# Conditioned transformer block: attention, gated feed-forward and final layer normalisation

A Trainium2 kernel in Tile, and a series of changes to it. Each change is traced through the code, then its result is given.

The kernel runs eight batches through a step loop of 32 units per batch. Each of the first 256 steps emits one `score_unit` and up to two `max_unit` calls on the tensor engine; then come any `values` matmuls and whatever `plan` registered for that step. Queries and keys, split into a high and a low part, are copied by DMA into four `qk2` buffers; `max_rows` adds the negated maxima as extra contraction rows, so that the score matmul subtracts them before `AF.Exp`. Matmul results share seven `bank` slots in PSUM, while attention sums have a separate one-slot pool. Tile orders reads and writes of a tile by their order in the code and makes a new tile wait for a released slot of its tag.

## The inputs

The reference program's inputs, by name, type and shape:

~~~text
x: float32 [8, 512, 256]
cond_256: float32 [8, 64]
L0_cond_attn_gamma_w: float32 [256, 64]
L0_cond_attn_beta_w: float32 [256, 64]
L0_cond_W_q: float32 [256, 256]
L0_cond_W_k: float32 [256, 256]
L0_cond_W_v: float32 [256, 256]
L0_cond_W_o: float32 [256, 256]
L0_cond_attn_alpha_w: float32 [256, 64]
L0_cond_ffn_gamma_w: float32 [256, 64]
L0_cond_ffn_beta_w: float32 [256, 64]
L0_cond_gate_w: float32 [1024, 256]
L0_cond_hidden_w: float32 [1024, 256]
L0_cond_out_w: float32 [256, 1024]
L0_cond_out_b: float32 [256]
L0_cond_ffn_alpha_w: float32 [256, 64]
L1_cond_weight: float32 [256]
L1_cond_bias: float32 [256]
L1_cond_lin_w: float32 [256, 64]
L1_cond_lin_b: float32 [256]
~~~

## The kernel

This version passes the check below.

~~~python
from contextlib import ExitStack
import numpy as np
import concourse.bacc as bacc
import concourse.bass as bass
import concourse.tile as tile
from concourse import mybir
from concourse._compat import with_exitstack
from concourse.bass_utils import run_bass_kernel_spmd
from concourse.masks import make_identity
F32 = mybir.dt.float32
F32R = mybir.dt.float32r
I32 = mybir.dt.int32
AF = mybir.ActivationFunctionType
ALU = mybir.AluOpType
AX = mybir.AxisListType
PSUM = bass.MemoryType.PSUM
P = 128
B, L, D = 8, 512, 256
H, DH = 16, 16
DP = 32
VB = 2 * DH + 2
DT = 64
DHID = 4 * D
NC = L // P
NCC = D // P
NF = DHID // P
NCH = 2 * B
L2 = L // 2
HS, KQ = 64, 59
EPS_RMS = 1e-6
EPS_LN = 1e-5
SCALE = 0.25
LEAD = 14
HTB = 4
EB = 5
@with_exitstack
def block_kernel(ctx: ExitStack, tc: tile.TileContext, a: dict, out: bass.AP):
    nc = tc.nc
    const = ctx.enter_context(tc.tile_pool(name="const", bufs=1))
    work = ctx.enter_context(tc.tile_pool(name="work", bufs=1))
    small = ctx.enter_context(tc.tile_pool(name="small", bufs=3))
    psum = ctx.enter_context(tc.tile_pool(name="psum", bufs=7, space=PSUM))
    avp = ctx.enter_context(tc.tile_pool(name="avp", bufs=1, space=PSUM))
    def bank(name):
        return psum.tile([P, L], F32, tag="bank", name=name)
    def raw_tile(shape, name):
        return work.tile(shape, F32, tag="hT", name=name, bufs=HTB)
    xn_of, x1_of = {}, {}
    rows_dma = []
    def load(dst, src):
        if rows_dma:
            with tc.issue_after(rows_dma[-1]):
                nc.sync.dma_start(out=dst, in_=src)
        else:
            nc.sync.dma_start(out=dst, in_=src)
    def load_xn(b):
        xn_of[b] = work.tile([P, NC, D], F32, tag="xn", name=f"xn{b}")
        load(xn_of[b], a["x"][b].rearrange("(p c) d -> p c d", c=NC))
    def load_x1(b):
        x1_of[b] = work.tile([P, NC, D], F32, tag="x1", name=f"x1_{b}", bufs=2)
        load(x1_of[b], a["x"][b].rearrange("(p c) d -> p c d", c=NC))
    load_xn(0)
    tT = const.tile([DT + 1, B], F32, name="tT")
    load(tT, a["tT"])
    conda = work.tile([DT + 1, 4 * D], F32, tag="e", name="conda", bufs=EB)
    load(conda, a["condw"][:, : 4 * D])
    condw = const.tile([DT + 1, 3 * D], F32, name="condw")
    wraw = {}
    def load_weight(n):
        wraw[n] = raw_tile([P, NCC, D], f"raw_{n}")
        load(wraw[n], a[n].rearrange("(c p) e -> p c e", p=P))
    for n in ("wq", "wk", "wv"):
        load_weight(n)
    gbT = const.tile([P, 4 * NCC, B], F32, name="gbT")
    NB = 4
    qk2 = [const.tile([P, 2, 2, L], F32R, name=f"qk2_{i}") for i in range(NB)]
    ident = const.tile([P, P], F32, name="ident")
    make_identity(nc, ident)
    for i, t in enumerate(qk2):
        engine = nc.vector if i < 2 else nc.gpsimd
        engine.memset(t[:, 0].bitcast(F32), 0.0)
        engine.memset(t[:, 1].bitcast(F32), 1.0)
    identr = const.tile([P, P], F32R, name="identr")
    nc.vector.tensor_copy(identr, ident)
    vaug = [const.tile([P, NC * H // 2 * VB + 1], F32, name=f"vaug{i}") for i in range(2)]
    for t in vaug:
        nc.gpsimd.memset(t, 1.0)
    def split(hi, lo, src, hi_engine, lo_engine):
        if hi_engine is nc.scalar:
            nc.scalar.copy(hi, src)
        else:
            hi_engine.tensor_copy(hi, src)
        lo_engine.tensor_tensor(lo, src, hi.bitcast(F32), ALU.subtract)
    def products(out, pairs):
        n = len(pairs)
        for i, (lh, ll, rh, rl) in enumerate(pairs):
            nc.tensor.matmul(out, lhsT=lh, rhs=rh, start=(i == 0), stop=False)
            nc.tensor.matmul(out, lhsT=lh, rhs=rl, start=False, stop=False)
            nc.tensor.matmul(out, lhsT=ll, rhs=rh, start=False, stop=(i == n - 1))
    def rsqrt(v, n, tag, engine):
        y = small.tile([P, n], I32, tag=f"y{tag}", name=f"y{tag}")
        t = small.tile([P, n], F32, tag=f"t{tag}", name=f"t{tag}")
        yf = y.bitcast(F32)
        nc.vector.tensor_scalar(y, v.bitcast(I32), -0.5, float(0x5F3759DF), ALU.mult, ALU.add)
        for _ in range(3):
            if engine is nc.vector:
                nc.vector.scalar_tensor_tensor(t, v, -0.5, yf, ALU.mult, ALU.mult)
                nc.vector.tensor_tensor(t, t, yf, ALU.mult)
                nc.vector.scalar_tensor_tensor(yf, t, 1.5, yf, ALU.add, ALU.mult)
            else:
                engine.tensor_tensor(t, v, yf, ALU.mult)
                engine.tensor_tensor(t, t, yf, ALU.mult)
                engine.tensor_scalar(t, t, -0.5, 1.5, ALU.mult, ALU.add)
                engine.tensor_tensor(yf, yf, t, ALU.mult)
        return yf
    def normed(dst, src, n, tag, engine):
        ss = small.tile([P, n], F32, tag=f"ss{tag}", name="ss")
        for c in range(n):
            sq = work.tile([P, D], F32, tag="sq", name="sq", bufs=1)
            nc.scalar.activation(sq, src[:, c, :], AF.Square, accum_out=ss[:, c : c + 1])
        v = small.tile([P, n], F32, tag=f"ms{tag}", name="ms")
        nc.vector.tensor_scalar(v, ss, 1.0 / D, EPS_RMS, ALU.mult, ALU.add)
        r = rsqrt(v, n, tag, engine)
        for c in range(n):
            nc.vector.tensor_scalar(dst[:, c, :], src[:, c, :], r[:, c : c + 1], None, ALU.mult)
    def transposed(xs, hi, lo, b, gb0, name, lo_engine):
        ps = bank(f"ps_t{name}").rearrange("p (k l) -> p k l", k=NCC)
        for cc in range(NCC):
            for c in range(2):
                nc.tensor.transpose(
                    ps[:, cc, c * P : (c + 1) * P], xs[:, c, cc * P : (cc + 1) * P], ident
                )
        for cc in range(NCC):
            gamma = gbT[:, gb0 + cc, b : b + 1]
            beta = gbT[:, gb0 + NCC + cc, b : b + 1]
            xf = work.tile([P, L2], F32, tag="xf", name="xf", bufs=2)
            nc.scalar.activation(xf, ps[:, cc], AF.Identity, bias=beta, scale=gamma)
            split(hi[:, cc], lo[:, cc], xf, nc.vector, lo_engine)
    def condition_rows(ps, b, blocks):
        t = work.tile([DT + 1, P], F32, tag="trep", name=f"trep{b}", bufs=2)
        nc.gpsimd.tensor_copy(t, tT[:, b : b + 1].broadcast_to([DT + 1, P]))
        for k, i in enumerate(blocks):
            nc.tensor.matmul(
                ps[:, k * D : (k + 1) * D],
                lhsT=t,
                rhs=condw[:, i * D : (i + 1) * D],
                start=True,
                stop=True,
            )
    w2p = {}
    def weight_parts(n, hi_engine, lo_engine):
        w2p[n] = tuple(const.tile([P, NCC, D], F32R, name=f"{n}_{i}") for i in "hl")
        split(*w2p[n], wraw.pop(n), hi_engine, lo_engine)
    def conditions():
        ps = bank("ps_gb")
        for i in range(4 * NCC):
            nc.tensor.matmul(
                ps[:, i * B : (i + 1) * B],
                lhsT=conda[:, i * P : (i + 1) * P],
                rhs=tT,
                start=True,
                stop=True,
            )
        nc.scalar.copy(gbT.rearrange("p i b -> p (i b)"), ps[:, : 4 * NCC * B])
    xT_of, stage, al_of = {}, {}, {}
    def parts_tile(name):
        return work.tile([P, 2, NCC, L], F32R, tag="T", name=name)
    def prep_norm(b):
        normed(xn_of[b], xn_of[b], NC, "a", nc.vector if b == 0 else nc.gpsimd)
    def prep_transpose(b, half):
        if half == 0:
            xT_of[b] = parts_tile(f"xT{b}")
        t = xT_of[b][:, :, :, half * L2 : (half + 1) * L2]
        xs = xn_of[b][:, 2 * half : 2 * half + 2]
        engine = nc.vector if b == 0 else nc.gpsimd
        transposed(xs, t[:, 0], t[:, 1], b, 0, f"a{b}_{half}", engine)
    qk_ps = {}
    def prep_qk(n, i, l0=0, l1=L):
        b, c = divmod(n, 2)
        x = xT_of[b]
        wh, wl = w2p[("wq", "wk")[i]]
        if l0 == 0:
            qk_ps[n, i] = bank(f"ps_qk{n}_{i}")
        ps = qk_ps[n, i][:, l0:l1]
        products(
            ps,
            [
                (
                    wh[:, cc, c * P : (c + 1) * P],
                    wl[:, cc, c * P : (c + 1) * P],
                    x[:, 0, cc, l0:l1],
                    x[:, 1, cc, l0:l1],
                )
                for cc in range(NCC)
            ],
        )
        if i == 0 and l0 == 0:
            stage[n] = work.tile([P, 4, L], F32R, tag="qks", name=f"qks{n}")
        t = stage[n][:, :, l0:l1]
        split(t[:, 1 + i], t[:, 3 * i], ps, nc.scalar, nc.vector)
    def qk_rows(g, us=(0, 1)):
        n, gp = divmod(g, 2)
        t = stage[n]
        dst = qk2[g % NB].rearrange("(r f) i u l -> r f i u l", f=4)
        for u in us:
            rows = slice((2 * gp + u) * 2 * DH, (2 * gp + u + 1) * 2 * DH)
            for f, parts in enumerate((t[:, 1:3], t[:, 1::2], t[:, 0::2])):
                d = nc.sync.dma_start(
                    out=dst[:, f, :, u, :].bitcast(F32), in_=parts[rows].bitcast(F32)
                )
        rows_dma.append(d.ins)
    def prep_v(b, half):
        x = xT_of[b]
        wh, wl = w2p["wv"]
        ps = bank(f"ps_v{b}_{half}").rearrange("p (c d) -> p c d", d=D)
        for i in range(2):
            c = slice((2 * half + i) * P, (2 * half + i + 1) * P)
            products(
                ps[:, i, :],
                [
                    (x[:, 0, cc, c], x[:, 1, cc, c], wh[:, cc, :], wl[:, cc, :])
                    for cc in range(NCC)
                ],
            )
        n = NC * H // 2
        dst = vaug[b % 2][:, : n * VB].rearrange("p (g e) -> p g e", e=VB)
        dst = dst[:, half * n // 2 : (half + 1) * n // 2]
        src = ps.rearrange("p c (h j d) -> p (c h) j d", j=2, d=DH)
        for j in range(2):
            nc.scalar.copy(dst[:, :, 3 * j : 3 * j + 2 * DH - 1 : 2], src[:, :, j])
    def prep_alpha(b):
        ps = bank(f"ps_al{b}")
        condition_rows(ps, b, (0,))
        al_of[b] = work.tile([P, D], F32, tag="ala", name=f"ala{b}")
        nc.vector.tensor_copy(al_of[b], ps[:, :D])
    def unit(i):
        g, r = divmod(i, 8)
        return (g, r // 2, r % 2) if g else (g, r % 4, r // 4)
    nmax, nparts = {}, {}
    def max_unit(i):
        g, qc, u = unit(i)
        if i % 8 == 0:
            nmax[g] = small.tile([P, NC, 2, 2], F32, tag="nm", name=f"nm{i}", bufs=2)
        t = qk2[g % NB]
        for j in range(2):
            ps = bank(f"ps_m{i}_{j}")
            rows = slice(j * HS, j * HS + KQ)
            nc.tensor.matmul(
                ps,
                lhsT=t[rows, 0, u, qc * P : (qc + 1) * P],
                rhs=t[rows, 1, u, :],
                start=True,
                stop=True,
            )
            nc.vector.tensor_reduce(
                nmax[g][:, qc, u, j : j + 1], ps, AX.X, ALU.max, negate=True
            )
        if i % 8 == 7 and g > 0:
            max_split(g)
    def max_split(g, us=slice(2)):
        if g not in nparts:
            nparts[g] = small.tile([P, NC, 2, 2, 2], F32R, tag="nhl", name=f"nhl{g}", bufs=2)
        t = nparts[g][:, :, us]
        split(t[..., 0], t[..., 1], nmax[g][:, :, us], nc.vector, nc.vector)
    def max_rows(g, us=(0, 1)):
        t = nparts[g][:, :, us[0] : us[-1] + 1]
        n = 4 * len(us)
        ps = bank(f"ps_mt{g}_{us[0]}").bitcast(F32R)[:n]
        for qc in range(NC):
            nc.tensor.transpose(
                ps[:, qc * P : (qc + 1) * P], t[:, qc].rearrange("p u j t -> p (u j t)"), identr
            )
        m = work.tile([n, L], F32R, tag="mrow", name=f"mrow{g}_{us[0]}")
        nc.scalar.copy(m, ps.bitcast(F32))
        for i in range(2 * len(us)):
            u, j = us[i // 2], i % 2
            r = j * HS + KQ
            d = nc.sync.dma_start(
                out=qk2[g % NB][r : r + 5 : 4, 0, u, :].bitcast(F32),
                in_=m[2 * i : 2 * i + 2].bitcast(F32),
            )
        rows_dma.append(d.ins)
    es = {}
    def score_unit(i):
        g, kc, u = unit(i)
        t = qk2[g % NB]
        e = work.tile([P, 2, L], F32, tag="e", name=f"e{i}", bufs=EB)
        for j in range(2):
            ps = bank(f"ps_s{i}_{j}")
            rows = slice(j * HS, (j + 1) * HS)
            nc.tensor.matmul(
                ps,
                lhsT=t[rows, 1, u, kc * P : (kc + 1) * P],
                rhs=t[rows, 0, u, :],
                start=True,
                stop=True,
            )
            nc.scalar.activation(e[:, j, :], ps, AF.Exp, scale=SCALE)
        es[g, kc, u] = e
    avs, ovs, ods = {}, {}, {}
    def values(g, kc, us=(1, 0)):
        b, i = divmod(g, 4)
        if g not in avs:
            avs[g] = avp.tile([P, L], F32, tag="av", name=f"av{g}")
        for u in us:
            e = es.pop((g, kc, u))
            for j in (1, 0):
                h = 2 * u + j
                v = (kc * H // 2 + 2 * i + u) * VB + 3 * j
                nc.tensor.matmul(
                    avs[g][h * DP : (h + 1) * DP, :],
                    lhsT=vaug[b % 2][:, v : v + DP],
                    rhs=e[:, j, :],
                    start=(kc == 0),
                    stop=(kc == NC - 1),
                )
        if kc < NC - 1 or 1 not in us:
            return
        sb = work.tile([P, L], F32, tag="avsb", name=f"avsb{g}")
        nc.scalar.copy(sb, avs.pop(g))
        c, gp = divmod(i, 2)
        if gp == 0:
            ovs[b, c] = work.tile([P, L], F32, tag="ov", name=f"ov{b}_{c}", bufs=2)
        if i == 0:
            ods[b] = work.tile([H, L], F32, tag="od", name=f"od{b}")
        nc.sync.dma_start(out=ovs[b, c][gp * HS : (gp + 1) * HS, :], in_=sb[0::2, :])
        for j in range(2):
            r = 4 * i + j
            first = (1, DP + 29)[j]
            nc.sync.dma_start(out=ods[b][r : r + 3 : 2, :], in_=sb[first :: 2 * DP, :])
    rhl, rrow, o_of = {}, {}, {}
    def denominators(b):
        od = ods.pop(b)
        ps = bank(f"ps_d{b}")[:, : NC * H]
        for c in range(NC):
            nc.tensor.transpose(
                ps[:, c * H : (c + 1) * H], od[:, c * P : (c + 1) * P], ident[:H, :H]
            )
        r = small.tile([P, NC, H], F32, tag="rec", name="rec", bufs=1)
        nc.vector.reciprocal(r, ps.rearrange("p (c h) -> p c h", h=H))
        t = small.tile([P, NC, 2, H], F32R, tag="rhl", name="rhl", bufs=1)
        split(t[:, :, 0], t[:, :, 1], r, nc.vector, nc.vector)
        rhl[b] = t
    def denominator_rows(b):
        t = rhl.pop(b)
        ps = bank(f"ps_dr{b}").bitcast(F32R)[: 2 * H]
        for c in range(NC):
            nc.tensor.transpose(
                ps[:, c * P : (c + 1) * P], t[:, c].rearrange("p t h -> p (t h)"), identr
            )
        rrow[b] = work.tile([2 * H, L], F32R, tag="rrow", name=f"rrow{b}")
        nc.scalar.copy(rrow[b], ps.bitcast(F32))
    def normalized(b, c):
        if c == 0:
            o_of[b] = parts_tile(f"o{b}")
        ov = ovs.pop((b, c))
        ps = bank(f"ps_n{b}_{c}")
        nc.tensor.matmul(ps, lhsT=selr[:, c, :], rhs=rrow[b], start=True, stop=True)
        nc.vector.tensor_tensor(ov, ov, ps, ALU.mult)
        split(o_of[b][:, 0, c], o_of[b][:, 1, c], ov, nc.scalar, nc.gpsimd)
    def attention_out(b, half):
        o = o_of[b]
        wh, wl = w2p["wo"]
        ps = bank(f"ps_ao{b}_{half}").rearrange("p (c d) -> p c d", d=D)
        for i in range(2):
            c = slice((2 * half + i) * P, (2 * half + i + 1) * P)
            products(
                ps[:, i, :],
                [(o[:, 0, k, c], o[:, 1, k, c], wh[:, k, :], wl[:, k, :]) for k in range(NCC)],
            )
        t = work.tile([P, 2, D], F32, tag="t", name=f"ao{b}_{half}", bufs=2)
        nc.vector.tensor_tensor(
            t, ps, al_of[b].unsqueeze(1).broadcast_to([P, 2, D]), ALU.mult
        )
        two = x1_of[b][:, 2 * half : 2 * half + 2, :]
        nc.gpsimd.tensor_tensor(two, t, two, ALU.add)
    rows = const.tile([P, 2, D], F32, name="rows")
    w2 = const.tile([P, D], F32, name="w2")
    wgh = [const.tile([P, NF, 2, NCC, P], F32R, name=f"wgh_{i}") for i in "hl"]
    wout = [const.tile([P, NF, D], F32R, name=f"wout_{i}") for i in "hl"]
    ob = const.tile([2 * DP, D], F32R, name="ob")
    one2 = const.tile([2 * DP, P], F32R, name="one2")
    selr = const.tile([2 * H, 2, P], F32R, name="selr")
    def load_rows():
        for i, n in enumerate(("weight", "bias")):
            load(rows[:, i, :], a[n].partition_broadcast(P))
        nc.gpsimd.tensor_tensor(w2, rows[:, 0, :], rows[:, 0, :], ALU.mult)
        raw = raw_tile([2 * DP, D], "raw_ob")
        load(raw, a["out_b"].partition_broadcast(2 * DP))
        nc.vector.tensor_copy(ob, raw)
        nc.vector.tensor_tensor(ob[DP:], raw[DP:], ob[DP:].bitcast(F32), ALU.subtract)
        nc.gpsimd.memset(one2.bitcast(F32), 0.0)
        for r in (0, DP):
            nc.gpsimd.memset(one2[r : r + 1].bitcast(F32), 1.0)
        sel = raw_tile([2 * H, 2, P], "sel")
        load(sel, a["sel"])
        nc.gpsimd.tensor_copy(selr, sel)
    def load_wo():
        load_weight("wo")
        weight_parts("wo", nc.scalar, nc.gpsimd)
    def load_wgh(f):
        raw = raw_tile([P, 2, NCC, P], f"rawg{f}")
        load(raw, a["wgh"][f])
        split(wgh[0][:, f], wgh[1][:, f], raw, nc.scalar, nc.gpsimd)
    def load_wout(f):
        raw = raw_tile([P, 2, D], f"rawo{f}")
        load(raw, a["wout"][f : f + 2].rearrange("f p d -> p f d"))
        split(wout[0][:, f : f + 2], wout[1][:, f : f + 2], raw, nc.scalar, nc.gpsimd)
    alf, shf, xs_of, fT, hTs, accs = {}, {}, {}, {}, {}, {}
    def ffn_rows(b):
        ps = bank(f"ps_fa{b}")
        condition_rows(ps, b, (1, 2))
        al = work.tile([P, D], F32, tag="alf", name=f"alf{b}")
        sh = work.tile([P, D], F32, tag="shf", name=f"shf{b}")
        nc.vector.tensor_copy(al, ps[:, :D])
        nc.scalar.activation(sh, ps[:, D:], AF.Tanh)
        nc.gpsimd.tensor_tensor(sh, sh, rows[:, 1, :], ALU.add)
        nc.gpsimd.tensor_tensor(sh, sh, rows[:, 0, :], ALU.mult)
        nc.gpsimd.tensor_tensor(sh, sh, rows[:, 1, :], ALU.add)
        alf[b], shf[b] = al, sh
    def ffn_norm(b, half):
        xs = work.tile([P, 2, D], F32, tag="xs", name=f"xs{b}_{half}")
        normed(xs, x1_of[b][:, 2 * half : 2 * half + 2], 2, "f", nc.gpsimd)
        xs_of[b, half] = xs
    def ffn_transpose(b, half):
        t = work.tile([P, 2, NCC, L2], F32R, tag="fT", name=f"fT{b}_{half}", bufs=2)
        transposed(xs_of.pop((b, half)), t[:, 0], t[:, 1], b, 2 * NCC, f"f{b}_{half}", nc.gpsimd)
        fT[b, half] = t
    def hidden(b, half, f):
        x = fT[b, half]
        ps = bank(f"ps_h{b}_{half}_{f}").rearrange("p (i l) -> p i l", i=2)
        for i in range(2):
            products(
                ps[:, i],
                [
                    (wgh[0][:, f, i, cc], wgh[1][:, f, i, cc], x[:, 0, cc], x[:, 1, cc])
                    for cc in range(NCC)
                ],
            )
        h = work.tile([P, L2], F32, tag="h", name=f"h{b}_{half}_{f}", bufs=2)
        nc.scalar.activation(h, ps[:, 0], AF.Tanh, scale=0.5)
        nc.vector.scalar_tensor_tensor(h, h, 1.0, ps[:, 0], ALU.add, ALU.mult)
        nc.vector.scalar_tensor_tensor(h, h, 0.5, ps[:, 1], ALU.mult, ALU.mult)
        t = work.tile([P, 2, L2], F32R, tag="hT", name=f"hT{b}_{half}_{f}", bufs=HTB)
        split(t[:, 0], t[:, 1], h, nc.scalar, nc.gpsimd)
        hTs[b, half, f] = t
    def ffn_out(b, half, f):
        if f == 0:
            accs[b, half] = bank(f"ps_y{b}_{half}").rearrange("p (c d) -> p c d", d=D)
            nc.tensor.matmul(
                accs[b, half],
                lhsT=one2,
                rhs=ob.unsqueeze(1).broadcast_to([2 * DP, 2, D]),
                start=True,
                stop=False,
            )
        ps, t = accs[b, half], hTs.pop((b, half, f))
        for c in range(2):
            for i, j in ((0, 0), (0, 1), (1, 0)):
                nc.tensor.matmul(
                    ps[:, c, :],
                    lhsT=t[:, i, c * P : (c + 1) * P],
                    rhs=wout[j][:, f, :],
                    start=False,
                    stop=(f == NF - 1 and c == 1 and i == 1),
                )
    def finish(b, half):
        n = 2
        x2 = x1_of[b][:, 2 * half : 2 * half + 2, :]
        t = work.tile([P, 2, D], F32, tag="t", name=f"t{b}_{half}", bufs=2)
        nc.vector.tensor_tensor(
            t, accs.pop((b, half)), alf[b].unsqueeze(1).broadcast_to([P, n, D]), ALU.mult
        )
        nc.vector.tensor_tensor(x2, t, x2, ALU.add)
        st = small.tile([P, n, 6], F32, tag="st", name="st")
        mv = small.tile([P, n, 2], F32, tag="mv", name="mv")
        for i in range(n):
            nc.vector.bn_stats(st[:, i, :], x2[:, i, :])
            nc.vector.bn_aggr(mv[:, i, :], st[:, i, :])
        v = small.tile([P, n], F32, tag="v", name="v")
        nc.vector.tensor_scalar(v, mv[:, :, 1], EPS_LN, None, ALU.add)
        r = rsqrt(v, n, "l", nc.vector)
        for i in range(n):
            nc.vector.tensor_scalar(
                x2[:, i, :], x2[:, i, :], mv[:, i, 0:1], r[:, i : i + 1], ALU.subtract, ALU.mult
            )
        engine = nc.vector if b == B - 1 else nc.gpsimd
        nc.vector.tensor_tensor(x2, x2, w2.unsqueeze(1).broadcast_to([P, n, D]), ALU.mult)
        engine.tensor_tensor(x2, x2, shf[b].unsqueeze(1).broadcast_to([P, n, D]), ALU.add)
        nc.sync.dma_start(
            out=out[b].rearrange("(p c) d -> p c d", c=NC)[:, 2 * half : 2 * half + 2, :], in_=x2
        )
    plan = {}
    def at(t, f, *args):
        plan.setdefault(t, []).append((f, args))
    UB = 32
    for b in range(B):
        t = UB * (b - 1)
        if b > 0:
            if b > 1:
                at(t - 12, load_xn, b)
            at(max(t, 4), prep_norm, b)
            for half in range(2):
                at(t + 11 + half, prep_transpose, b, half)
                at(t + 13 + half, prep_qk, 2 * b, half)
                at(t + 16 + half, prep_v, b, half)
                at(t + 26 + half, prep_qk, 2 * b + 1, half)
            at(t + 14, qk_rows, 4 * b)
            at(t + 17, qk_rows, 4 * b + 1)
            at(t + 27, qk_rows, 4 * b + 2)
            at(t + 33, qk_rows, 4 * b + 3)
        at(t + UB + 18, load_x1, b)
        at(t + UB + 20, prep_alpha, b)
        t = UB * (b + 1)
        at(t + 3, denominators, b)
        at(t + 4, denominator_rows, b)
        for half in range(2):
            at(t + 5 + half, normalized, b, half)
            at(t + 8 + half, attention_out, b, half)
        at(t + 10, ffn_rows, b)
        for half in range(2):
            t0 = t + 14 + 16 * half
            at(t0 - 4, ffn_norm, b, half)
            at(t0 - 1, ffn_transpose, b, half)
            for f in range(NF):
                at(t0 + 2 * f, hidden, b, half, f)
                at(t0 + 2 * f + 3, ffn_out, b, half, f)
            at(t0 + 2 * NF + 2, finish, b, half)
    at(6, load_rows)
    at(7, load_wo)
    for f in range(NF):
        at(8 + 2 * f, load_wgh, f)
        if f % 2 == 0:
            at(9 + 4 * f, load_wout, f)
    nu = UB * B
    weight_parts("wq", nc.vector, nc.vector)
    prep_norm(0)
    conditions()
    weight_parts("wk", nc.scalar, nc.gpsimd)
    weight_parts("wv", nc.scalar, nc.gpsimd)
    for half in range(2):
        prep_transpose(0, half)
    for half in range(2):
        for i in range(2):
            prep_qk(0, i, half * L2, (half + 1) * L2)
    qk_rows(0, (0,))
    qk_rows(0, (1,))
    qk_rows(1)
    m = 0
    for u in range(2):
        for _ in range(4):
            max_unit(m)
            m += 1
        max_split(0, slice(u, u + 1))
        if u == 0:
            max_rows(0, (0,))
            prep_v(0, 0)
            prep_v(0, 1)
    at(3, max_rows, 0, (1,))
    at(0, prep_qk, 1, 0)
    at(1, prep_qk, 1, 1)
    at(3, qk_rows, 2)
    at(3, load_xn, 1)
    at(3, load, condw, a["condw"][:, 4 * D :])
    at(5, qk_rows, 3)
    for i in range(max(plan) + 1):
        if i < nu:
            score_unit(i)
            for _ in range(2):
                if m < min(nu, i + min(LEAD, 11 + i // 2) + 1):
                    max_unit(m)
                    m += 1
            if i % 8 == 4 and i + 4 < nu:
                max_rows((i + 4) // 8)
        if 1 <= i <= 8:
            g, kc, u = unit(i - 1)
            values(g, kc, (u,))
        if i % 2 == 1 and 11 <= i <= nu + 1:
            values(*unit(i - 3)[:2])
        for f, args in plan.get(i, ()):
            f(*args)
def kernel(**inputs):
    g = {k: np.asarray(v) for k, v in inputs.items()}
    l0 = {k[len("L0_cond_") :]: v for k, v in g.items() if k.startswith("L0_cond_")}
    l1 = {k[len("L1_cond_") :]: v for k, v in g.items() if k.startswith("L1_cond_")}
    tT = np.ones((DT + 1, B), np.float32)
    tT[:DT] = g["cond_256"].T
    condw = np.zeros((DT + 1, 7 * D), np.float32)
    names = ("attn_gamma_w", "attn_beta_w", "ffn_gamma_w", "ffn_beta_w", "attn_alpha_w", "ffn_alpha_w")
    for i, w in enumerate([l0[n] for n in names] + [l1["lin_w"]]):
        condw[:DT, i * D : (i + 1) * D] = w.T
    condw[DT, 6 * D :] = l1["lin_b"]
    def hidden_blocks(w):
        return w.reshape(NF, P, NCC, P).transpose(0, 3, 2, 1)
    sel = np.zeros((2, H, 2, 8, DH), np.float32)
    for h in range(H):
        sel[:, h, h // 8, h % 8] = 1.0
    sel = sel.reshape(2 * H, 2, P)
    arrays = {
        "x": g["x"],
        "tT": tT,
        "condw": condw,
        "wq": l0["W_q"].T,
        "wk": l0["W_k"].T,
        "wv": l0["W_v"].T,
        "wo": l0["W_o"].T,
        "sel": sel,
        "wgh": np.stack([hidden_blocks(l0["gate_w"]), hidden_blocks(l0["hidden_w"])], axis=2),
        "wout": l0["out_w"].T.reshape(NF, P, D),
        "out_b": l0["out_b"],
        "weight": l1["weight"],
        "bias": l1["bias"],
    }
    arrays = {k: np.ascontiguousarray(v) for k, v in arrays.items()}
    nc = bacc.Bacc("TRN2", target_bir_lowering=False, num_devices=1)
    aps = {
        k: nc.dram_tensor(k, v.shape, mybir.dt.from_np(v.dtype), kind="ExternalInput").ap()
        for k, v in arrays.items()
    }
    out = nc.dram_tensor("out", (B, L, D), F32, kind="ExternalOutput").ap()
    with tile.TileContext(nc, schedule_with_timeline_sim=True) as tc:
        block_kernel(tc, aps, out)
    r = run_bass_kernel_spmd(nc, [arrays], core_ids=[0])
    return r.results[0]["out"]
~~~

## The check

Each version is built for the chip and then run in the instruction-level simulator with its race detector on. The run must end, and the outputs must be finite and agree with the reference within bounds. A version can fail by a data race (a PSUM bank conflict among them), a semaphore race, a deadlock, NaN or inf, wrong values, a read of memory that it has not written, or a refusal by the build. The simulator fills memory that was never written with NaN and refuses most reads of bytes that still belong to an earlier tile. Tile gives a tile its slot at its first write; tiles of one tag take their slots in the order in which the code first writes them, while other ready work may be reordered; a deadlock over slots is found when the kernel is built.

## Change 1, to the kernel above

~~~diff
--- before.py
+++ after.py
@@ -123,7 +123,7 @@
         r = rsqrt(v, n, tag, engine)
         for c in range(n):
             nc.vector.tensor_scalar(dst[:, c, :], src[:, c, :], r[:, c : c + 1], None, ALU.mult)
-    def transposed(xs, hi, lo, b, gb0, name, lo_engine):
+    def transposed(xs, hi, lo, b, gb0, name, lo_engines=(nc.gpsimd, nc.gpsimd)):
         ps = bank(f"ps_t{name}").rearrange("p (k l) -> p k l", k=NCC)
         for cc in range(NCC):
             for c in range(2):
@@ -134,8 +134,9 @@
             gamma = gbT[:, gb0 + cc, b : b + 1]
             beta = gbT[:, gb0 + NCC + cc, b : b + 1]
             xf = work.tile([P, L2], F32, tag="xf", name="xf", bufs=2)
-            nc.scalar.activation(xf, ps[:, cc], AF.Identity, bias=beta, scale=gamma)
-            split(hi[:, cc], lo[:, cc], xf, nc.vector, lo_engine)
+            nc.vector.tensor_scalar(xf, ps[:, cc], gamma, beta, ALU.mult, ALU.add)
+            nc.scalar.activation(hi[:, cc], ps[:, cc], AF.Identity, bias=beta, scale=gamma)
+            lo_engines[cc].tensor_tensor(lo[:, cc], xf, hi[:, cc].bitcast(F32), ALU.subtract)
     def condition_rows(ps, b, blocks):
         t = work.tile([DT + 1, P], F32, tag="trep", name=f"trep{b}", bufs=2)
         nc.gpsimd.tensor_copy(t, tT[:, b : b + 1].broadcast_to([DT + 1, P]))
@@ -161,7 +162,7 @@
                 start=True,
                 stop=True,
             )
-        nc.scalar.copy(gbT.rearrange("p i b -> p (i b)"), ps[:, : 4 * NCC * B])
+        nc.vector.tensor_copy(gbT.rearrange("p i b -> p (i b)"), ps[:, : 4 * NCC * B])
     xT_of, stage, al_of = {}, {}, {}
     def parts_tile(name):
         return work.tile([P, 2, NCC, L], F32R, tag="T", name=name)
@@ -172,8 +173,8 @@
             xT_of[b] = parts_tile(f"xT{b}")
         t = xT_of[b][:, :, :, half * L2 : (half + 1) * L2]
         xs = xn_of[b][:, 2 * half : 2 * half + 2]
-        engine = nc.vector if b == 0 else nc.gpsimd
-        transposed(xs, t[:, 0], t[:, 1], b, 0, f"a{b}_{half}", engine)
+        engines = (nc.vector if b == 0 else nc.gpsimd, nc.gpsimd)
+        transposed(xs, t[:, 0], t[:, 1], b, 0, f"a{b}_{half}", engines)
     qk_ps = {}
     def prep_qk(n, i, l0=0, l1=L):
         b, c = divmod(n, 2)
@@ -424,7 +425,7 @@
         xs_of[b, half] = xs
     def ffn_transpose(b, half):
         t = work.tile([P, 2, NCC, L2], F32R, tag="fT", name=f"fT{b}_{half}", bufs=2)
-        transposed(xs_of.pop((b, half)), t[:, 0], t[:, 1], b, 2 * NCC, f"f{b}_{half}", nc.gpsimd)
+        transposed(xs_of.pop((b, half)), t[:, 0], t[:, 1], b, 2 * NCC, f"f{b}_{half}")
         fT[b, half] = t
     def hidden(b, half, f):
         x = fT[b, half]
@@ -499,7 +500,7 @@
         if b > 0:
             if b > 1:
                 at(t - 12, load_xn, b)
-            at(max(t, 4), prep_norm, b)
+            at(t, prep_norm, b)
             for half in range(2):
                 at(t + 11 + half, prep_transpose, b, half)
                 at(t + 13 + half, prep_qk, 2 * b, half)
@@ -526,12 +527,12 @@
                 at(t0 + 2 * f, hidden, b, half, f)
                 at(t0 + 2 * f + 3, ffn_out, b, half, f)
             at(t0 + 2 * NF + 2, finish, b, half)
-    at(6, load_rows)
-    at(7, load_wo)
+    at(2, load_rows)
+    at(4, load_wo)
     for f in range(NF):
-        at(8 + 2 * f, load_wgh, f)
+        at(6 + 2 * f, load_wgh, f)
         if f % 2 == 0:
-            at(9 + 4 * f, load_wout, f)
+            at(7 + 4 * f, load_wout, f)
     nu = UB * B
     weight_parts("wq", nc.vector, nc.vector)
     prep_norm(0)
@@ -540,34 +541,31 @@
     weight_parts("wv", nc.scalar, nc.gpsimd)
     for half in range(2):
         prep_transpose(0, half)
-    for half in range(2):
         for i in range(2):
             prep_qk(0, i, half * L2, (half + 1) * L2)
-    qk_rows(0, (0,))
-    qk_rows(0, (1,))
-    qk_rows(1)
-    m = 0
     for u in range(2):
-        for _ in range(4):
-            max_unit(m)
-            m += 1
+        qk_rows(0, (u,))
+        for i in range(4):
+            max_unit(4 * u + i)
+        if u == 0:
+            prep_v(0, 0)
         max_split(0, slice(u, u + 1))
+        max_rows(0, (u,))
         if u == 0:
-            max_rows(0, (0,))
-            prep_v(0, 0)
+            qk_rows(1)
+            load_xn(1)
+            load(condw, a["condw"][:, 4 * D :])
             prep_v(0, 1)
-    at(3, max_rows, 0, (1,))
+    m = 8
     at(0, prep_qk, 1, 0)
     at(1, prep_qk, 1, 1)
-    at(3, qk_rows, 2)
-    at(3, load_xn, 1)
-    at(3, load, condw, a["condw"][:, 4 * D :])
-    at(5, qk_rows, 3)
+    at(1, qk_rows, 2)
+    at(2, qk_rows, 3)
     for i in range(max(plan) + 1):
         if i < nu:
             score_unit(i)
             for _ in range(2):
-                if m < min(nu, i + min(LEAD, 11 + i // 2) + 1):
+                if m < min(nu, i + LEAD + 1):
                     max_unit(m)
                     m += 1
             if i % 8 == 4 and i + 4 < nu:
~~~

The change computes `hi` on the scalar engine and `xf` on the vector engine directly from PSUM in `transposed`, reorders the preamble, moves loads and `qk_rows` calls earlier, and drops the ramp on `max_unit` lookahead. Two things are to be checked: whether `hi[:, cc]` plus `lo[:, cc]` reconstructs the scaled, shifted value, and whether `qk_rows(2)` and `qk_rows(3)` precede every `max_unit` reading `qk2[2]` and `qk2[3]`.

In `transposed` the vector engine leaves the whole affine value in `xf`, and the activation writes the same map to `hi[:, cc]`. The subtraction reads `xf` and `hi[:, cc].bitcast(F32)`, the stored bits. Whatever rounding the activation made, `lo[:, cc]` holds `xf` minus the stored `hi`, so the pair restores `xf` up to the rounding of `lo`. Both engines read one bank, and the Trainium skill's PSUM page calls simultaneous access a collision; Tile serialises that pair.

The loop starts with `m = 8`, and `i + LEAD + 1` is `i + 15`. Two calls a step put units 8 to 15 in steps 0 to 3 and unit 16 in step 4; unit 24 comes at step 10. `prep_qk(1, 0)` and `prep_qk(1, 1)` run at steps 0 and 1, `qk_rows(2)` later in step 1, `qk_rows(3)` in step 2. Both buffers are filled before their first read.

In the preamble, units 0 to 3 read `u` 0 and units 4 to 7 read `u` 1, each after its `qk_rows(0, (u,))`. `load_xn(1)` follows both `prep_transpose(0, half)`, whose transposes free the one `xn` slot.

Verdict: it passes the check.

Result: the version passed the check.

## Change 2, to the kernel above

~~~diff
--- before.py
+++ after.py
@@ -33,6 +33,7 @@
 LEAD = 14
 HTB = 4
 EB = 5
+ORDERED = {mybir.EngineType.PE}
 @with_exitstack
 def block_kernel(ctx: ExitStack, tc: tile.TileContext, a: dict, out: bass.AP):
     nc = tc.nc
@@ -563,22 +564,23 @@
     at(3, load_xn, 1)
     at(3, load, condw, a["condw"][:, 4 * D :])
     at(5, qk_rows, 3)
-    for i in range(max(plan) + 1):
-        if i < nu:
-            score_unit(i)
-            for _ in range(2):
-                if m < min(nu, i + min(LEAD, 11 + i // 2) + 1):
-                    max_unit(m)
-                    m += 1
-            if i % 8 == 4 and i + 4 < nu:
-                max_rows((i + 4) // 8)
-        if 1 <= i <= 8:
-            g, kc, u = unit(i - 1)
-            values(g, kc, (u,))
-        if i % 2 == 1 and 11 <= i <= nu + 1:
-            values(*unit(i - 3)[:2])
-        for f, args in plan.get(i, ()):
-            f(*args)
+    with tc.manual_schedule(engines=ORDERED):
+        for i in range(max(plan) + 1):
+            if i < nu:
+                score_unit(i)
+                for _ in range(2):
+                    if m < min(nu, i + min(LEAD, 11 + i // 2) + 1):
+                        max_unit(m)
+                        m += 1
+                if i % 8 == 4 and i + 4 < nu:
+                    max_rows((i + 4) // 8)
+            if 1 <= i <= 8:
+                g, kc, u = unit(i - 1)
+                values(g, kc, (u,))
+            if i % 2 == 1 and 11 <= i <= nu + 1:
+                values(*unit(i - 3)[:2])
+            for f, args in plan.get(i, ()):
+                f(*args)
 def kernel(**inputs):
     g = {k: np.asarray(v) for k, v in inputs.items()}
     l0 = {k[len("L0_cond_") :]: v for k, v in g.items() if k.startswith("L0_cond_")}
~~~

The change wraps the main step loop in `tc.manual_schedule` with `ORDERED` holding only the PE, so tensor-engine instructions there keep code order. Two things are to be checked: whether `bank` slots keep turning over for the ordered PE while `ps_fa` waits on the `alf` and `shf` slots, and whether each `e` slot that `score_unit` claims is freed by `values` matmuls earlier in PE order.

`ffn_rows(b + 1)` stands at step 32b + 74 and `finish(b, 1)` at 32b + 80. `alf` and `shf` have one slot each, so `ps_fa` keeps its bank until `finish(b, 1)` has read the old pair. `accs[b, 1]` keeps another from step 32b + 65. Two of seven banks are pinned and five remain. The other banks filled in between are read by Activation or DVE instructions, which are outside `ORDERED`: exps and reduces proceed while the copy into `al` waits. The PE thus reaches `ffn_out(b, 1, 7)` at 32b + 79, `finish(b, 1)` needs nothing of `ffn_rows(b + 1)`, and its reads free `alf`, `shf` and its own bank; the copy into `al` and the `AF.Tanh` into `sh` then free that of `ps_fa`.

From step 11, odd step i runs `values(*unit(i - 3)[:2])`, which consumes units i - 3 and i - 2. Before it the live `e` tiles are i - 3 to i, four of `EB = 5`. Unit i needs one of the five slots free; the last matmul of unit i - 5 stands at step i - 3 or i - 2, so at most units i - 4 to i - 1 still hold slots. In steps 1 to 8 each unit is consumed one step later. PE order therefore frees each slot before the `score_unit` that needs it.

Verdict: it passes the check.

Result: the version passed the check.

## Change 3, to the kernel above

~~~diff
--- before.py
+++ after.py
@@ -567,7 +567,7 @@
         if i < nu:
             score_unit(i)
             for _ in range(2):
-                if m < min(nu, i + min(LEAD, 11 + i // 2) + 1):
+                if m < min(nu, i + LEAD + 1):
                     max_unit(m)
                     m += 1
             if i % 8 == 4 and i + 4 < nu:
~~~

The change replaces the ramped lookahead `min(LEAD, 11 + i // 2)` with a constant `LEAD` in the bound that paces `max_unit` in the main loop. Two things are to be checked: whether `qk_rows(2)` and `qk_rows(3)` are emitted before the first `max_unit` calls that read `qk2[2]` and `qk2[3]`, and whether the seven `bank` slots still turn over under the resulting order of first writes.

`m` is 8 at loop entry, and the bound is now `i + 15` with at most two calls per step. Steps 0 to 3 emit units 8 to 15, step 4 emits 16 and 17, step 5 emits 18 and 19, and then one unit follows per step. The ramp gave step 5 the bound 19, so only unit 19 moves, from step 6 to step 5. Group 2 starts with unit 16 at step 4, after `at(3, qk_rows, 2)`; group 3 starts with unit 24 at step 10, after `at(5, qk_rows, 3)`. Each buffer is written before its first read.

In the `bank` order, the two tiles of `max_unit(19)` now precede those of `score_unit(6)`. Each is filled by one matmul and freed by its own `tensor_reduce`, which writes `nmax[2]`, a tile that has had its slot since unit 16. No bank is pinned at this point: `ffn_rows(0)` comes at step 42 and `accs[0, 0]` at step 49. All seven slots keep turning over.

Verdict: it passes the check.

Result: the version passed the check.
